# A change to a kernel

A Trainium2 kernel in raw Bass. Each change is traced through the code before it is run; then its result is given, and at the end why.

## The inputs

The reference program's inputs, by name, type and shape:

~~~text
x: float32 [1, 4096, 512]
ctx_1024: float32 [1, 3202, 512]
g_xattn: float32 [1]
g_ffn: float32 [1]
L0_xattn_w_sim: float32 [1536]
L0_xattn_b_sim: float32 [1]
L0_xattn_W_qv: float32 [2048, 512]
L0_xattn_b_qv: float32 [512]
L0_ffn_w_router: float32 [512, 8]
L0_ffn_b_router: float32 [8]
L0_ffn_w1: float32 [8, 512, 2048]
L0_ffn_b1: float32 [8, 2048]
L0_ffn_w2: float32 [8, 2048, 512]
L0_ffn_b2: float32 [8, 512]
~~~

## The kernel

This version passes the check below. Parts that the changes do not touch are left out, as marked.

~~~python
from contextlib import ExitStack
import concourse.bass as bass
from concourse import mybir
ALU = mybir.AluOpType
ACT = mybir.ActivationFunctionType
F32 = mybir.dt.float32
F16 = mybir.dt.float16
I32 = mybir.dt.int32
U32 = mybir.dt.uint32
AX = mybir.AxisListType
RMAX = bass.bass_isa.ReduceOp.max
P = 128
# ... lines 13 to 18 left out
EARLY = 30000
SMALL = 51700
NEVER = -1e30
class Steps:
    def __init__(self, eng, sem, call, per, start=0):
        self.eng, self.sem, self.per, self.n = eng, sem, per, 0
        self.base = call * per + start
    def step(self, instruction):
        instruction.then_inc(self.sem, 1)
        self.n += 1
        assert self.n <= self.per
    def wait(self):
        self.eng.wait_ge(self.sem, self.base + self.n)
# ... lines 32 to 34 left out
def apart(eng, passed):
    eng.sem_inc(passed, 1)
# ... lines 37 to 40 left out
def cutter(arena):
    off = [0]
    def take(shape, dtype, at=None):
        n = 1
        for s in shape:
            n *= s
        words = n * (2 if dtype == F16 else 4) // 4
        a = off[0] if at is None else at
        if at is None:
            off[0] += words
        assert a + words <= arena.shape[1], (a + words, arena.shape)
        v = arena[:, a:a + words]
        if dtype != F32:
            v = v.bitcast(dtype)
        names = "abcdef"[:len(shape)]
        if len(shape) > 1:
            v = v.rearrange(f"p ({' '.join(names)}) -> p {' '.join(names)}",
                            **{names[i]: shape[i] for i in range(1, len(shape))})
        return v
    return take, off
class ExpertWeights:
    CH = 8
    SK = 6
    def __init__(self, nc, st, arena, at, w1, b1, w2):
        def sem(name):
            return st.enter_context(nc.semaphore(name))
        self.w1, self.b1, self.w2 = w1, b1, w2
        self.E, self.D, self.F = E, D, F = w1.shape
        self.KD, self.KF = D // P, F // P
        take, _ = cutter(arena[:, at:])
        self.w1s = take([2, self.KD * F], F16)
# ... lines 72 to 85 left out
        D, F, KF = self.D, self.F, self.KF
# ... lines 87 to 109 left out
    def scales(self, dve, u, second):
        s = Steps(dve, self.s_step, u, self.SK)
        mw, wp2, hp2, hb = self.mw, self.wp2, self.hp2, self.hb
        dve.wait_ge(self.mx_all, u + 1)
        s.link(dve.tensor_scalar(mw, mw, TINY, None, ALU.max))
        s.link(dve.tensor_scalar(wp2.bitcast(I32), mw.bitcast(I32), EXPONENT, None, ALU.bitwise_and))
        if second:
            s.step(dve.tensor_scalar(self.s2.bitcast(I32), wp2.bitcast(I32), -1, float((254 + TOP) << 23),
                                     ALU.mult, ALU.add))
            s.link(dve.tensor_scalar(self.inv2, wp2, hp2[:, 0:1], 2.0 ** (-2 * TOP), ALU.mult, ALU.mult))
            s.n += 2
            dve.sem_inc(self.s_step, 2)
        else:
            s.step(dve.tensor_scalar(self.s1.bitcast(I32), wp2.bitcast(I32), -1, float((254 + TOP) << 23),
                                     ALU.mult, ALU.add))
            s.link(dve.scalar_tensor_tensor(out=hb, in0=mw, scalar=float(self.D), in1=self.mb, op0=ALU.mult,
                                            op1=ALU.add))
            s.link(dve.tensor_scalar(hp2.bitcast(I32), hb.bitcast(I32), EXPONENT, None, ALU.bitwise_and))
            dve.tensor_scalar(self.inv1, wp2, 2.0 ** -TOP / LN_SCALE, None, ALU.mult)
            s.link(dve.tensor_scalar(self.sh.bitcast(I32), hp2.bitcast(I32), -1, float((254 + TOP) << 23),
                                     ALU.mult, ALU.add))
    def split(self, second):
        return (self.w2s, self.s2) if second else (self.w1s, self.s1)
    def high_part(self, act, u, c, second):
# ... lines 134 to 137 left out
        act.mul(w[:, 0, c * n:(c + 1) * n], self.raw[:, c * n:(c + 1) * n], sc[:, 0:1]).then_inc(self.s_hi, 1)
# ... lines 139 to 141 left out
        dve.wait_ge(self.s_hi, self.CH * u + c + 1)
        dve.scalar_tensor_tensor(out=w[:, 1, c * n:(c + 1) * n], in0=self.raw[:, c * n:(c + 1) * n],
                                 scalar=sc[:, 0:1], in1=w[:, 0, c * n:(c + 1) * n], op0=ALU.mult,
                                 op1=ALU.subtract).then_inc(self.s_lo, 1)
class MergeOperands:
    def __init__(self, nc, st, arena, at, NB, w_qv, b_qv, g_x, g_f, w_r, b_r, hc):
        def sem(name):
            return st.enter_context(nc.semaphore(name))
        self.w_qv, self.b_qv, self.g_x, self.g_f, self.w_r, self.b_r, self.hc = w_qv, b_qv, g_x, g_f, w_r, b_r, hc
        self.D = D = w_qv.shape[1]
        self.KD = KD = D // P
# ... lines 153 to 167 stand in the diff
        self.mx = take([5], F32)
        self.u, self.up2, self.sig, self.rp2, self.rsc = (take([1], F32) for _ in range(5))
        self.sc3 = take([3], F32)
        self.cY, self.cR, self.tx, self.tf, self.rw = (take([1], F32) for _ in range(5))
        self.gx, self.gf = take([1], F32), take([1], F32)
        self.hcn = take([KD], F32)
        self.t1 = take([2], F32)
        self.w_loaded = [sem(f"w_loaded_{n}") for n in range(4)]
        self.p_loaded, self.mx_done, self.mx_router, self.mx_all, self.prep, self.w_hi, self.w_lo, self.t_done = (
            sem(s) for s in ("p_loaded", "mx_done", "mx_router", "mx_all", "prep", "w_hi", "w_lo", "t_done"))
        self.f_loaded = [sem("f_loaded_0"), sem("f_loaded_1")]
        self.x_loaded = [sem("x2_loaded_0"), sem("x2_loaded_1")]
        self.y_done = sem("y_done")
    def load_feats(self, sp, feats, b, v):
        sp.dma_start_transpose(self.ft[v].rearrange("p f s k i -> p (f s k) i"),
                               feats[bass.ds(b * 256, 256)].rearrange("i f s d -> i (f s d)"))\
            .then_inc(self.f_loaded[v], 16)
    def load_x(self, sp, x, b, v):
        sp.dma_start(self.x2[v], x[bass.ds(b * 256, 256), :].rearrange("(q p) d -> p q d", p=P))\
            .then_inc(self.x_loaded[v], 16)
    def load_small(self, sp):
        sp.dma_start(self.bqb, self.b_qv.partition_broadcast(P)).then_inc(self.p_loaded, 16)
        sp.dma_start(self.brb, self.b_r.partition_broadcast(P)).then_inc(self.p_loaded, 16)
        sp.dma_start(self.gx, self.g_x.partition_broadcast(P)).then_inc(self.p_loaded, 16)
        sp.dma_start(self.gf, self.g_f.partition_broadcast(P)).then_inc(self.p_loaded, 16)
# ... lines 193 to 199 stand in the diff
        if n:
# ... lines 201 to 207 stand in the diff
        dve.tensor_reduce(self.mx[:, 4:5], self.wr.rearrange("p k e -> p (k e)"), AX.X, ALU.max,
                          apply_absolute_value=True).then_inc(self.mx_router, 1)
    def reduce_max(self, pool):
        pool.wait_ge(self.mx_router, 1)
        pool.wait_ge(self.mx_done, 4)
        pool.partition_all_reduce(self.mx, self.mx, P, RMAX).then_inc(self.mx_all, 1)
    def scales(self, dve):
        mx, t1, u, up2, sig, sc3 = self.mx, self.t1, self.u, self.up2, self.sig, self.sc3
# ... lines 216 to 222 stand in the diff
        s.link(dve.scalar_tensor_tensor(out=t1[:, 1:2], in0=mx[:, 2:3], scalar=32.0, in1=mx[:, 1:2],
                                        op0=ALU.mult, op1=ALU.max))
        s.link(dve.scalar_tensor_tensor(out=u, in0=t1[:, 1:2], scalar=cinv, in1=t1[:, 0:1],
                                        op0=ALU.mult, op1=ALU.max))
        s.link(dve.tensor_scalar(up2.bitcast(I32), u.bitcast(I32), EXPONENT, None, ALU.bitwise_and))
        s.link(dve.tensor_scalar(sig.bitcast(I32), up2.bitcast(I32), -1, float((254 + TOP) << 23),
                                 ALU.mult, ALU.add))
        s.step(dve.tensor_scalar(sc3[:, 0:1], sig, 1 / LN_SCALE, None, ALU.mult))
        s.step(dve.tensor_scalar(sc3[:, 1:2], sig, cinv, None, ALU.mult))
        s.step(dve.tensor_scalar(sc3[:, 2:3], sig, cinv, 32.0, ALU.mult, ALU.mult))
        self.scaled = self.steps = s.n
    def router_scale(self, dve):
        mx, t1, rp2, rsc, wr, wrs = self.mx, self.t1, self.rp2, self.rsc, self.wr, self.wrs
        s = Steps(dve, self.prep, 0, 40)
        s.n = self.steps
        s.link(dve.tensor_scalar(t1[:, 0:1], mx[:, 4:5], TINY, None, ALU.max))
        s.link(dve.tensor_scalar(rp2.bitcast(I32), t1[:, 0:1].bitcast(I32), EXPONENT, None, ALU.bitwise_and))
        s.step(dve.tensor_scalar(self.cR, rp2, 2.0 ** -TOP / LN_SCALE, None, ALU.mult))
        s.link(dve.tensor_scalar(rsc.bitcast(I32), rp2.bitcast(I32), -1, float((254 + TOP) << 23),
                                 ALU.mult, ALU.add))
        s.link(dve.tensor_scalar(wrs[:, :, 0, :], wr, rsc[:, 0:1], None, ALU.mult))
        s.step(dve.scalar_tensor_tensor(out=wrs[:, :, 1, :], in0=wr, scalar=rsc[:, 0:1], in1=wrs[:, :, 0, :],
                                        op0=ALU.mult, op1=ALU.subtract))
# ... lines 246 to 251 stand in the diff
    def fold_part(self, dve, k):
        s = Steps(dve, self.prep, 0, 40)
# ... lines 254 to 263 stand in the diff
        dve.wait_ge(self.t_done, 2)
        s.step(dve.tensor_scalar(self.cY, self.up2, self.tx[:, 0:1], 2.0 ** -TOP, ALU.mult, ALU.mult))
        s.step(dve.tensor_scalar(self.bqb, self.bqb, self.tx[:, 0:1], None, ALU.mult))
    def gates(self, act):
# ... lines 268 to 287 stand in the diff
    D = x.shape[1]
    KD = D // P
    NI, J = x.shape[0], ctx.shape[0]
    IB = 256
    NB = NI // IB
    QT = IB // P
    U = NI // P
    JT = -(-J // P)
    FT = mg.FT
    JR = J - (JT - 1) * P
    TC = 4
    CW = TC * P
    NC = -(-J // CW)
    TILES = [(TC * c, min(TC * c + TC, JT)) for c in range(NC)]
    COLS = [(CW * c, min(CW * c + CW, J)) for c in range(NC)]
    NPAIR = JT // 2
    LAST = NC - 1
    XR = 4
    BLANKS = 3
    FIRST = ((0, 1, 2, 3, 5, 7, 8), (4, 6, 9, 10, 11, 12, 13))
    assert TILES[LAST][1] - TILES[LAST][0] == 2 and JT == 2 * NPAIR
# ... lines 309 to 314 stand in the diff
    w1b = take([D], F32)
    row0 = take([D], F32)
    assert off[0] == mg.scores
    S = take([2, J + -J % 4], F32)
    assert off[0] >= mg.end
    at = off[0]
    ctxN = take([JT, 2, D], F16)
    raw = take([JT, D], F32, at + 4 * D)
    at = off[0]
    PT = take([LAST, 2 * TC, P], F16)
    junk = take([CW * TC], F16, at + 4 * D)
    PTl = take([3, P], F16)
    stage = take([2, 2, CW], F16)
    stl = take([3, P], F16)
    xs = take([XR, QT, D], F32)
    feat = take([2, 2, 2, D], F16)
# ... lines 331 to 334 left out
    ew, ewt = take([U], F32), take([QT], F32)
# ... lines 336 to 352 left out
    psT = [ps[:, 6 + n, :].bitcast(F16).rearrange("p (k i) -> p k i", i=P) for n in range(2)]
    psQ = ps[:, 3, :].bitcast(F16).rearrange("p (k i) -> p k i", i=P)
    psY_first = ps[:, 2:4, :]
    psX, psH = ps[:, 0, 0:P], ps[:, 1, 0:KD + 1]
    def sem(name):
        return st.enter_context(nc.semaphore(name))
# ... lines 359 to 366 left out
    x_loaded, ln_step, ln_sd, ln_hi, ln_lo, e_out = (sem(s) for s in ("x_loaded", "ln_step", "ln_sd", "ln_hi", "ln_lo",
                                                                      "e_out"))
    ew_made, ew_step = sem("ew_made"), sem("ew_step")
    row_step, row_hi, q0_done, q0_ready = (sem(s) for s in ("row_step", "row_high", "q0_done", "q0_ready"))
    q_turned = [sem(f"q_turned_{q}") for q in range(QT)]
    qk_done, scores_ready, max_done, m_step, exp_done, hi_done, p_ready, l_step, av_done = (
        sem(s) for s in ("qk_done", "scores_ready", "max_done", "m_step", "exp_done", "hi_done", "p_ready",
                         "l_step", "av_done"))
    pt_turned = [sem(f"pt_turned_{c}") for c in range(NC)]
    acc_step, f_hi, f_lo = (sem(s) for s in ("acc_step", "f_hi", "f_lo"))
    f_out = [sem(f"f_out_{v}") for v in range(2)]
    hc_step, hc_w, top_done, hc_all, f_ready, hc_done = (sem(s) for s in (
        "hc_step", "hc_w", "top_done", "hc_all", "f_ready", "hc_done"))
    rows_blank = sem("rows_blank")
    sp_passed, dve_passed = sem("sp_passed"), sem("dve_passed")
    mg.f_lo, mg.f_all = f_lo, 2 * U
# ... lines 383 to 388 stand in the diff
    def xrow(b, q):
        return xs[:, bass.ds(b % XR, 1), q, :].rearrange("p o d -> p (o d)")
    def sync(sp):
        def load_x(b):
            if not isinstance(b, int) or b:
                sp.wait_ge(x_loaded, 16 * b)
                apart(sp, sp_passed)
            sp.dma_start(xs[:, bass.ds(b % XR, 1)].rearrange("p o q d -> p (o q) d"),
                         x[bass.ds(b * IB, IB), :].rearrange("(q p) d -> p q d", p=P)).then_inc(x_loaded, 16)
        def load_ctx(c):
            a, z = TILES[c]
# ... lines 400 to 406 left out
        def turn_q(u, q):
            sp.wait_ge(row_step, RK * (u + 1))
# ... lines 409 to 411 left out
            sp.dma_start_transpose(qT[:, q], qh[:, q].rearrange("p s d -> p (s d)")).then_inc(q_turned[q], 16)
# ... lines 413 to 422 left out
                sp.dma_start_transpose(PTl, stl.rearrange("p n j -> p (n j)")).then_inc(pt_turned[c], 16)
        def store_e(b):
            sp.wait_ge(ln_lo, QT * (b + 1))
            apart(sp, sp_passed)
            sp.dma_start(feats[bass.ds(b * IB, IB), 0].rearrange("(q p) s d -> p q (s d)", p=P),
                         eh.rearrange("p q s d -> p q (s d)")).then_inc(e_out, 16)
        def store_f(u, par):
            sp.wait_ge(f_lo, 2 * u + 2)
            apart(sp, sp_passed)
            sp.dma_start(feats[bass.ds(u * P, P), 1:3].rearrange("p f s d -> p (f s d)"),
                         feat[:, par].rearrange("p f s d -> p (f s d)")).then_inc(f_out[par], 16)
# ... lines 434 to 447 stand in the diff
                    store_e(1)
                if c == 3 and loads:
                    if not first:
                        sp.wait_ge(acc_step, 2 * (u - 2))
                        apart(sp, sp_passed)
                    load_x(b + 2)
                if c == 4 and not first:
                    store_f(u - 3, 1)
                if c == 5 and norms:
                    store_e(b + 1)
            if piece is not None:
                blank_rows(*piece)
            if last:
                load_first()
            for c in range(NC):
                if not last:
                    turn_p(u, c)
                if c == 3 and norms:
# ... lines 466 to 471 stand in the diff
                sp.wait_ge(f_out[v], 16 * (U // 2))
            mg.load_feats(sp, feats, 0, 0)
            mg.load_x(sp, x, 0, 0)
            sp.wait_ge(p_ready, NC * U)
            mg.load_feats(sp, feats, 1, 1)
            mg.load_x(sp, x, 1, 1)
        for v in range(2):
            sp.sem_inc(f_out[v], 16)
        load_x(0)
        sp.dma_start(w23b, w_sim[D:3 * D].rearrange("(n d) -> n d", n=2).partition_broadcast(P))\
            .then_inc(w23_loaded, 16)
# ... lines 483 to 493 left out
        for j in range(TC, JT):
            turn_ctx(j)
        load_x(2)
        turn_q(2, 0)
        store_e(0)
        for c in range(NC):
            turn_p(0, c)
        mg.load_small(sp)
        turn_q(3, 1)
        sp.wait_ge(made, 8)
        body(1, first=True, piece=(0, 1))
# ... lines 505 to 511 stand in the diff
        for v in range(2):
            sp.wait_ge(f_out[v], 16 * (U // 2 + 1))
    def gpsimd(pool):
        pool.memset(zero, 0.0).then_inc(made, 1)
        pool.memset(lneps, LN_EPS / LN_SCALE ** 2).then_inc(made, 1)
        pool.memset(onesf, 1.0).then_inc(made, 1)
        pool.memset(stl, 0.0).then_inc(made, 1)
        pool.memset(identf, 0.0).then_inc(made, 1)
        pool.memset(raw[:, JT - 1, :], 0.0).then_inc(tail_zero, 1)
        pool.wait_ge(made, 5)
        pool.affine_select(out=identf, in_=identf, compare_op=ALU.not_equal, fill=1.0, base=0,
# ... lines 523 to 527 left out
        mg.reduce_max(pool)
    def vector(dve):
# ... lines 530 to 565 left out
        def query_rows(u, b, q, row, at):
            s = Steps(dve, row_step, u, RK, at)
# ... lines 568 to 574 left out
        def query_lo(u, q, row):
            dve.wait_ge(row_hi, u + 1)
            dve.tensor_tensor(qh[:, q, 1, :], row, qh[:, q, 0, :], ALU.subtract).then_inc(row_step, 1)
# ... lines 578 to 614 left out
        def tail_low():
            low = slice(COPIES[1], COPIES[1] + JR)
            dve.wait_ge(ct_turned[LAST], 32)
            dve.tensor_copy(ctxN[low, JT - 1, 0, :], ctxN[low, JT - 1, 1, :]).then_inc(c_tail, 1)
# ... lines 619 to 626 left out
        def low(u, par, c):
            dve.wait_ge(hi_done, NC * u + c + 1)
            p = slot(par, c)
            if c < LAST:
                dve.scalar_tensor_tensor(out=stage[:, c % 2, 1, :], in0=p, scalar=pscale[:, c:c + 1],
                                         in1=stage[:, c % 2, 0, :], op0=ALU.mult, op1=ALU.subtract)\
                   .then_inc(p_ready, 1)
            else:
                dve.scalar_tensor_tensor(out=stl[:, 1, :], in0=p[:, 0:P], scalar=pscale[:, c:c + 1],
                                         in1=stl[:, 0, :], op0=ALU.mult, op1=ALU.subtract)
                dve.scalar_tensor_tensor(out=stl[:, 2, COPIES[2]:COPIES[2] + JR], in0=p[:, P:P + JR],
                                         scalar=pscale[:, c:c + 1], in1=stl[:, 2, 0:JR], op0=ALU.mult,
                                         op1=ALU.subtract).then_inc(p_ready, 1)
# ... lines 640 to 668 left out
        def output_lows(u, q):
            for n, v in enumerate((hq, ehs)):
                dve.wait_ge(f_hi, 2 * u + n + 1)
                dve.tensor_tensor(feat[:, q, n, 1, :], v, feat[:, q, n, 0, :], ALU.subtract).then_inc(f_lo, 1)
        def half(b, i, first=False, last=False, norms=True):
            u = 2 * b + i
            par, old = i, 1 - i
            ob = b if i else b - 1
            for c in range(NC):
                if not last:
                    chunk_max(NC * u + c, par, c)
                if not (last and i):
                    low(u - 1, old, c)
                if c == 0 and not (last and i):
                    pool_top(u - 1, ob, old)
                if norms and i and c in (2, 5):
# ... lines 685 to 690 stand in the diff
                    for k in range(KD):
                        mg.fold_part(dve, k)
                if c == 2:
                    if not (first and not i):
                        output_lows(u - 3, old)
                    if not (last and i):
                        pool_rows(u - 1, ob, old)
                if norms and not i:
                    if c == 2:
                        norm_stats(b + 1)
                    if c == 3:
# ... lines 702 to 704 left out
                    if c == 5:
                        norm_weight(b + 1)
                if first and not i:
                    if c == 0:
                        norm_lo(1)
                    if c == 1:
                        norm_weight(1)
                if norms and i and c in (0, 3):
                    query_rows(2 * b + 2 + c // 3, b + 1, c // 3, row0, 0)
                if last and not i:
                    if c == 4:
# ... lines 716 to 725 stand in the diff
                row_max(u, par, NC * (u + 1))
        def total_top():
            s = Steps(dve, hc_all, 0, 4)
            dve.wait_ge(top_done, 1)
            s.link(dve.tensor_reduce(gtop, psX, AX.X, ALU.max))
            s.step(dve.tensor_scalar(ngt, gtop, -1.0, None, ALU.mult))
        def total_weight():
            dve.wait_ge(f_ready, 1)
            dve.tensor_tensor(fw, f, wt, ALU.mult).then_inc(hc_all, 1)
        def total_rows():
            dve.wait_ge(hc_done, 1)
# ... lines 737 to 806 left out
        low(0, 0, 0)
        chunk_max(FIRST[1][2], 1, 2)
        low(0, 0, 1)
        chunk_max(FIRST[1][3], 1, 3)
        low(0, 0, 2)
        chunk_max(FIRST[1][4], 1, 4)
        low(0, 0, 3)
        query_rows(3, 1, 1, row0, 0)
        chunk_max(FIRST[1][5], 1, 5)
        low(0, 0, 4)
        chunk_max(FIRST[1][6], 1, 6)
        row_max(1, 1, 2 * NC)
        low(0, 0, 5)
        query_lo(3, 1, row0)
        low(0, 0, 6)
        pool_top(0, 0, 0)
        value_scale()
        pool_rows(0, 0, 0)
        row_sum(0, 0)
        half(1, 0, first=True)
        half(1, 1, first=True)
        with dve.Fori(2, NB - 1) as b:
            half(b, 0)
            half(b, 1)
        for i in range(2):
# ... lines 832 to 839 stand in the diff
        output_lows(U - 1, 1)
    def scalar(act):
        def squares(c):
            a, z = TILES[c]
            act.wait_ge(ctx_loaded[c], 16)
            if c == LAST:
                act.wait_ge(tail_loaded, 16 * len(COPIES))
            if c:
                act.wait_ge(c_sum, c)
            act.activation(junk[:, 0:(z - a) * D], raw[:, a:z, :].rearrange("p j d -> p (j d)"), ACT.Square,
                           accum_out=csum[:, c:c + 1]).then_inc(c_sum, 1)
# ... lines 851 to 856 left out
        def query_high(u, q, row, ready):
            act.wait_ge(row_step, ready)
            if not isinstance(u, int) or u >= 4:
                act.wait_ge(q_turned[q], 8 * (u - q) - 16)
# ... lines 861 to 865 left out
        def norm_hi(b):
            if not isinstance(b, int) or b:
                act.wait_ge(e_out, 16 * b)
# ... lines 869 to 871 left out
        def scores(n, bank, par, c, freed=None):
# ... lines 873 to 905 left out
        def output_highs(u, q):
            for n, v in enumerate((hq, ehs)):
# ... lines 908 to 911 left out
        def half(b, i, first=False, last=False, norms=True):
            u = 2 * b + i
            par, old = i, 1 - i
            for c in range(NC):
                if not last:
                    scores(NC * u + c, c % 4, par, c, NC * (u - 2) + c + 1)
                if not (last and i):
                    probabilities(u - 1, old, c)
                if c == 1 and not (last and i):
                    pool_weight(u - 1)
                if c == 2 and not (first and not i):
                    output_highs(u - 3, old)
                if norms and not i:
                    if c == 3:
                        norm_sd(b + 1)
                    if c == 4:
                        norm_hi(b + 1)
                if norms and i and c in (1, 4):
# ... lines 930 to 939 stand in the diff
            act.wait_ge(hc_all, 2)
            act.activation(f, tz[:, 0:1], ACT.Exp, bias=ngt[:, 0:1]).then_inc(f_ready, 1)
        act.wait_ge(made, 4)
        act.activation(warm, zero, ACT.Sqrt, bias=lneps[:, 0:1], scale=1.0)
        norm_sd(0)
        squares(0)
        query_high(0, 0, rowbuf[0], 2)
        squares(1)
        split_high(0)
        squares(2)
        split_high(1)
# ... lines 951 to 962 left out
        scores(FIRST[0][0], 0, 0, 0)
# ... lines 964 to 966 left out
        scores(FIRST[0][1], 1, 0, 1)
        split_high(10)
        split_high(11)
        scores(FIRST[0][2], 2, 0, 2)
        norm_sd(1)
        scores(FIRST[0][3], 3, 0, 3)
        split_high(12)
        scores(FIRST[1][0], 0, 1, 0)
        query_high(2, 0, row0, RK * 2 + 2)
        scores(FIRST[0][4], 1, 0, 4)
        scores(FIRST[1][1], 2, 1, 1)
        norm_hi(0)
        scores(FIRST[0][5], 3, 0, 5)
        scores(FIRST[0][6], 0, 0, 6)
        scores(FIRST[1][2], 1, 1, 2)
# ... lines 982 to 984 left out
        scores(FIRST[1][3], 2, 1, 3)
        scores(FIRST[1][4], 3, 1, 4)
        probabilities(0, 0, 2)
        scores(FIRST[1][5], 0, 1, 5)
        scores(FIRST[1][6], 1, 1, 6)
        probabilities(0, 0, 3)
        probabilities(0, 0, 4)
        probabilities(0, 0, 5)
        query_high(3, 1, row0, RK * 3 + 2)
        probabilities(0, 0, 6)
        pool_weight(0)
        half(1, 0, first=True)
        half(1, 1, first=True)
        with act.Fori(2, NB - 1) as b:
            half(b, 0)
            half(b, 1)
        for i in range(2):
# ... lines 1002 to 1010 stand in the diff
        def sums(c):
            pe.wait_ge(c_sum, c + 1)
            if c >= 2:
                pe.wait_ge(g_step, GK * (c - 2) + 1)
            pe.matmul(psN[c % 2][:, c:c + 1], onesf, csum[:, c:c + 1], start=True, stop=True).then_inc(n_done, 1)
        def turn(j):
            pe.wait_ge(c_lo, j // 2 + 1)
            if j >= 2:
                pe.wait_ge(ct_out[j % 2], j // 2)
            for s in range(2):
                for k in range(KD):
                    mm = pe.transpose(psT[j % 2][:, s * KD + k, :], ctxN[:, j, s, k * P:(k + 1) * P], ident)
            mm.then_inc(ct_done, 1)
        def turn_query(q, out):
            pe.wait_ge(row_step, 2 * QT + q + 1)
# ... lines 1026 to 1029 left out
        def first_scores(q, c):
# ... lines 1031 to 1035 left out
            scores(n % 4, q, c)
        def scores(bank, q, c):
# ... lines 1038 to 1044 left out
        def products(u, q, c, first=False):
            pe.wait_ge(pt_turned[c], 16 * (u + 1))
            if c == 0 and not first:
# ... lines 1048 to 1057 left out
        def half(b, i, first=False, last=False):
            u = 2 * b + i
            for c in range(NC):
                if not last:
                    if c == 0:
                        pe.wait_ge(q_turned[i], 16 * b)
                    pe.wait_ge(scores_ready, NC * u + c - 1)
                    scores(c % 4, i, c)
                if first and not i and c == LAST:
                    pe.wait_ge(c_tail, 1)
                products(u - 2, i, c, first)
                if last and not i and c == 4:
                    pe.wait_ge(hc_step, HK * U)
                    pe.wait_ge(scores_ready, NC * U)
                    pe.matmul(psX, tz[:, 0:1].broadcast_to([P, P]), identf, start=True, stop=True).then_inc(top_done, 1)
                if last and i and c == 2:
# ... lines 1074 to 1113 left out
        half(1, 0, first=True)
        half(1, 1, first=True)
# ... lines 1116 to 1118 left out
        for i in range(2):
            half(NB, i, last=True)
        pe.wait_ge(scores_ready, NC * U)
        for q in range(QT):
            mg.merge(pe, q, psY_first)
        pe.wait_ge(acc_step, 2 * U)
    return sync, gpsimd, vector, scalar, tensor
def merge_and_route(nc, st, ps, arena, cst, x, feats, rows, x1_out, mg, ew):
    D = x.shape[1]
    KD = D // P
    NI = x.shape[0]
    IB = 256
    NB, QT = NI // IB, IB // P
# ... lines 1132 to 1134 left out
    FT = mg.FT
# ... lines 1136 to 1138 left out
    assert ew.CH == 8 and LAST == 5
    FAR = 8192.0
    take, _ = cutter(arena[:, mg.end:EARLY])
    Wt = mg.Wt
    ft, x2 = mg.ft, mg.x2
    xn = take([QT, D], F32)
    row = [take([QT, ROW], F32) for _ in range(3)]
    halves = [r.bitcast(F16) for r in row]
    xT = take([QT, 2, KD, P], F16)
# ... lines 1148 to 1156 left out
    mask = take([QT, E], F16)
# ... lines 1158 to 1162 left out
    tri, ones = take([P], F16), take([P], F16)
    trif = take([P], F32)
    ident = cst["ident"]
    bqb, brb, wrs, cY, cR, tf = mg.bqb, mg.brb, mg.wrs, mg.cY, mg.cR, mg.tf
    psY, psY_first = [ps[:, 0:2, :], ps[:, 6:8, :]], ps[:, 2:4, :]
    psR = [ps[:, n, :].bitcast(F16).rearrange("p (c i) -> p c i", i=P) for n in (2, 5)]
# ... lines 1169 to 1171 left out
    def sem(name):
        return st.enter_context(nc.semaphore(name))
    made, start = sem("made2"), sem("start")
    f_loaded, x_loaded = mg.f_loaded, mg.x_loaded
    x_stored = [sem("x1_stored_0"), sem("x1_stored_1")]
    y_done = mg.y_done
# ... lines 1178 to 1181 left out
    sp_passed, dve_passed, pool_passed = (sem(f"{e}_passed_2") for e in ("sp", "dve", "pool"))
# ... lines 1183 to 1185 left out
    RK = R1 + 20 + QT
    RB = RK * (NB - 1)
    RQ1, RQ = 9, 9 + 21
    def sync(sp):
        sp.dma_start(ew.b1n, ew.b1.rearrange("e (f p) -> (e f) p", p=P)).then_inc(ew.b1_loaded, 16)
        def store(b, v, n):
            sp.wait_ge(y_step, YK * b + 2 * QT)
            apart(sp, sp_passed)
            sp.dma_start(x1_out[bass.ds(b * IB, IB), :].rearrange("(q p) d -> p q d", p=P), x2[v])\
# ... lines 1195 to 1198 left out
        with sp.Fori(0, NB // 2 - 1) as n:
            for v in range(2):
                sp.wait_ge(y_done, QT * (2 * n + v + 1))
                apart(sp, sp_passed)
                mg.load_feats(sp, feats, 2 * n + v + 2, v)
# ... lines 1204 to 1206 left out
                mg.load_x(sp, x, 2 * n + v + 2, v)
        store(NB - 2, 0, NB // 2 - 1)
        sp.wait_ge(y_step, YB + 9)
        sp.dma_start(x1_out[(NB - 1) * IB:NB * IB, :].rearrange("(q p) d -> p q d", p=P), x2[1])\
            .then_inc(x_stored[1], 16)
        sp.wait_ge(x_stored[1], 16 * (NB // 2))
    def gpsimd(pool):
        pool.wait_ge(mg.f_lo, mg.f_all)
# ... lines 1215 to 1234 left out
        def send_block(n, v):
            pool.wait_ge(r_step, RK * (2 * n + v + 1))
# ... lines 1237 to 1253 left out
    def vector(dve):
        def y_part(b, v, q, first=False):
            s = Steps(dve, y_step, b, YK)
            s.n = 2 * q
            s.link(dve.tensor_tensor(x2[v][:, q, :], x2[v][:, q, :], bqb, ALU.add))
            dve.wait_ge(y_done, QT * b + q + 1)
            s.step(dve.scalar_tensor_tensor(out=x2[v][:, q, :], in0=(psY_first if first else psY[v])[:, q, :], scalar=cY[:, 0:1],
                                            in1=x2[v][:, q, :], op0=ALU.mult, op1=ALU.add))
        def norm_part(b, v, n):
# ... lines 1263 to 1265 left out
            for q in range(QT):
                s.step(dve.bn_stats(stats[:, q, :], x2[v][:, q, :]))
# ... lines 1268 to 1273 left out
            for q in range(QT):
                s.step(dve.tensor_scalar(xn[:, q, :], x2[v][:, q, :], mv[:, q, 0:1], rs[:, q:q + 1],
# ... lines 1276 to 1279 left out
            assert s.n == YK
        def route_1(base, qs, ready):
            s = Steps(dve, r_step, 0, RK, base)
            n = qs.stop - qs.start
            dve.wait_ge(logits, ready)
# ... lines 1285 to 1302 left out
        def route_2(s, c, qs, v, exps, free, passed):
            n = qs.stop - qs.start
            info = row[v][:, qs, D:D + 4]
            first, last = qs.start, qs.stop - 1
# ... lines 1307 to 1311 left out
            s.step(dve.tensor_copy(base[:, first, :], count))
# ... lines 1313 to 1318 left out
            for q in range(first + 1, last + 1):
                s.link(dve.tensor_tensor(base[:, q, :], base[:, q - 1, :], psK[:, QT + q - 1, :], ALU.add))
            s.step(dve.tensor_tensor(count, base[:, last, :], psK[:, QT + last, :], ALU.add))
# ... lines 1322 to 1337 left out
        def route_1_of(c):
            s = route_1(RK * c, slice(0, QT), c + 1)
            assert s.n == R1
        def route_2_of(c, v, n):
            s = Steps(dve, r_step, c, RK)
            s.n = R1
            s = route_2(s, bass.ds(c * QT, QT), slice(0, QT), v, c + 1, n + 1, c + 1)
            assert s.n == RK, (s.n, RK)
        def route_1_last(q):
            s = route_1(RB + RQ * q, slice(q, q + 1), NB + q)
            assert s.n == RQ1
        def route_2_last(q):
            s = Steps(dve, r_step, 0, RK, RB + RQ * q)
            s.n = RQ1
            s = route_2(s, slice((NB - 1) * QT + q, (NB - 1) * QT + q + 1), slice(q, q + 1), 2, NB + q, None, NB + q)
            assert s.n == RQ, (s.n, RQ)
        def pre_last():
            s = Steps(dve, y_step, NB - 1, YK + 1)
            for q in range(QT):
                s.step(dve.tensor_tensor(x2[1][:, q, :], x2[1][:, q, :], bqb, ALU.add))
        def rows_last(q):
# ... lines 1359 to 1362 left out
            s.link(dve.scalar_tensor_tensor(out=x2[1][:, q, :], in0=psY[1][:, q, :], scalar=cY[:, 0:1],
                                            in1=x2[1][:, q, :], op0=ALU.mult, op1=ALU.add))
            s.link(dve.bn_stats(stats[:, q, :], x2[1][:, q, :]))
            apart(dve, dve_passed)
            s.step(dve.bn_aggr(mv[:, q, :], stats[:, q, :]))
        def norm_last(q):
# ... lines 1369 to 1372 left out
            s.step(dve.tensor_scalar(xn[:, q, :], x2[1][:, q, :], mv[:, q, 0:1], rs[:, q:q + 1],
# ... lines 1374 to 1383 left out
        def body(b, v, n, routed=2):
            dve.wait_ge(x_loaded[v], 16 * (n + 1))
            if routed == 2:
                route_2_of(b - 2, v, n - 1)
            y_part(b, v, 0, not routed)
            if routed:
                route_1_of(b - 1)
            y_part(b, v, 1, not routed)
            norm_part(b, v, n)
        body(0, 0, 0, routed=0)
# ... lines 1394 to 1400 left out
        body(1, 1, 0, routed=1)
        with dve.Fori(1, NB // 2 - LAST) as n:
            body(2 * n, 0, n)
            body(2 * n + 1, 1, n)
        dve.wait_ge(ew.en_made, 2)
        for n in range(NB // 2 - LAST, NB // 2):
            for v in range(2):
                if 2 * n + v == NB - 1:
                    break
                body(2 * n + v, v, n)
# ... lines 1411 to 1415 left out
                if m == 4:
                    ew.scales(dve, 0, False)
# ... lines 1418 to 1432 left out
    def scalar(act):
        def body(b, v, n, routed=True):
            if routed:
                c = b - 1
                for q in range(QT):
                    act.wait_ge(turned, QT * c + q + 1)
                    act.copy(xT[:, q].rearrange("p s k i -> p (s k) i"), psR[q]).then_inc(xt_ready, 1)
                act.wait_ge(r_step, RK * c + 3 + 2 * QT)
                act.activation(ex, lgx, ACT.Exp).then_inc(e_done, 1)
            act.wait_ge(y_step, YK * b + 4 * QT)
            act.activation(sd, mv[:, :, 1], ACT.Sqrt, bias=lneps[:, 0:1], scale=1 / LN_SCALE ** 2)\
               .then_inc(sd_done, 1)
            act.wait_ge(row_free[v], n + 1)
            for q in range(QT):
                act.wait_ge(y_step, YK * b + 4 * QT + 2 + q)
                act.copy(halves[v][:, q, 0:D], xn[:, q, :]).then_inc(hi_done, 1)
# ... lines 1449 to 1460 left out
        def tail():
# ... lines 1462 to 1464 left out
            act.wait_ge(r_step, RK * (NB - 2) + 3 + 2 * QT)
# ... lines 1466 to 1472 left out
        body(0, 0, 0, routed=False)
        body(1, 1, 0)
        with act.Fori(1, NB // 2 - LAST) as n:
            body(2 * n, 0, n)
            body(2 * n + 1, 1, n)
        for n in range(NB // 2 - LAST, NB // 2):
            for v in range(2):
                if 2 * n + v == NB - 1:
                    break
                body(2 * n + v, v, n)
# ... lines 1483 to 1486 left out
    def tensor(pe):
        def merge(b, v, q, k0, k1, old=True):
            if old and k0 == 0:
                pe.wait_ge(y_step, YK * (b - 2) + 2 * q + 2)
            for k in range(k0, k1):
                for s, r in ((0, 0), (0, 1), (1, 0)):
                    mm = pe.matmul(psY[v][:, q, :], ft[v][:, k // KD, s, k % KD, q * P:(q + 1) * P], Wt[:, k, r, :],
                                   start=(k + s + r == 0), stop=(k == FT - 1 and s == 1))
            if k1 == FT:
# ... lines 1496 to 1517 left out
        def counts(c):
            pe.wait_ge(r_step, RK * c + R1)
# ... lines 1520 to 1530 left out
        def body(b, v, n, old=True):
            pe.wait_ge(f_loaded[v], 16 * (n + 1))
            merge(b, v, 0, 0, 6, old)
            if old:
                counts(b - 2)
            merge(b, v, 0, 6, FT, old)
            if not old:
                pe.wait_ge(ew.b1_loaded, 16)
                pe.transpose(psB, ew.b1n, cst["identf"]).then_inc(ew.b1_turned, 1)
            turn_rows(b - 1, 1 - v)
            merge(b, v, 1, 0, 6, old)
            router(b - 1)
            merge(b, v, 1, 6, FT, old)
        def last_body():
# ... lines 1545 to 1550 left out
            merge(b, 1, 0, 9, FT)
# ... lines 1552 to 1559 left out
            merge(b, 1, 1, 10, FT)
# ... lines 1561 to 1564 left out
        body(1, 1, 0, old=False)
        with pe.Fori(1, NB // 2 - 1) as n:
            body(2 * n, 0, n)
            body(2 * n + 1, 1, n)
        body(NB - 2, 0, NB // 2 - 1)
        last_body()
    return sync, gpsimd, vector, scalar, tensor, sent
def experts(nc, st, ps, arena, cst, ew, b2, rows, out, sent, rows_sent):
    E, D, F, KD, KF, CH, SK = ew.E, ew.D, ew.F, ew.KD, ew.KF, ew.CH, ew.SK
# ... lines 1574 to 1578 left out
    take, off = cutter(arena[:, :EARLY])
    hT = take([KF, 2, CAP], F16)
    XT = take([2, KD, CAP], F16, off[0] + -off[0] % 16)
    off[0] += -off[0] % 16 + KD * CAP
    info = take([ST, 4], F32)
    h32 = [take([CAP], F32) for _ in range(2)]
    w2s = ew.w2s = take([2, KF * D], F16)
# ... lines 1586 to 1594 left out
    def sem(name):
        return st.enter_context(nc.semaphore(name))
# ... lines 1597 to 1603 left out
    def sync(sp):
# ... lines 1605 to 1607 left out
        def turn_rows(e):
            for h in range(2):
                sp.dma_start_transpose(XT.rearrange("p s k c -> p (s k) c")[:, :, h * HALF:(h + 1) * HALF],
                                       rows[bass.ds(e * CAP + h * HALF, HALF), 0:D].bitcast(F16))\
# ... lines 1612 to 1651 left out
    def vector(dve):
# ... lines 1653 to 1665 left out
        def layer_1(e, first=False):
            for f in range(KF):
                n = e * KF + f
                if f == 14 and not first:
# ... lines 1670 to 1673 left out
                if f == 5:
                    ew.scales(dve, 2 * e + 1, True)
# ... lines 1676 to 1680 left out
        def layer_2(e, more=True):
            for t in range(ST):
# ... lines 1683 to 1690 left out
                if more:
# ... lines 1692 to 1694 left out
                    if t == 2:
                        ew.scales(dve, 2 * e + 2, False)
# ... lines 1697 to 1701 left out
        layer_1(0, first=True)
# ... lines 1703 to 1707 left out
    def scalar(act):
        def layer_1(e):
            for f in range(KF):
# ... lines 1711 to 1719 left out
                act.mul(hT[:, f, 0, :], h32[f % 2], sh[:, 0:1]).then_inc(h_hi, 1)
                if 5 <= f < 5 + CH:
                    ew.high_part(act, 2 * e + 1, f - 5, True)
        def layer_2(e, more=True):
            for t in range(ST):
# ... lines 1725 to 1731 left out
                act.mul(oa[t % 2], o32[t % 2], al[1][:, t:t + 1]).then_inc(o_scaled, 1)
# ... lines 1733 to 1771 left out
def gated_layer(nc, x, ctx, g_x, g_f, w_sim, b_sim, w_qv, b_qv, w_r, b_r, w1, b1, w2, b2, out):
    x, ctx, out = (a.rearrange("o n d -> (o n) d") for a in (x, ctx, out))
    NI, D = x.shape
# ... lines 1775 to 1777 left out
    with ExitStack() as st:
        def sbuf(name, shape, dtype):
            return st.enter_context(nc.sbuf_tensor(name, shape, dtype))[:]
        arena = sbuf("arena", [P, 52400], F32)
        cst = {"ident": sbuf("ident", [P, P], F16), "identf": sbuf("identf", [P, P], F32),
# ... lines 1783 to 1786 left out
        feats = nc.dram_tensor("feats", [NI, 3, 2, D], F16, kind="Internal").ap()
        rows = nc.dram_tensor("rows", [E * CAP, ROW], F32, kind="Internal").ap()
        mg = MergeOperands(nc, st, arena, SMALL, NI // 256, w_qv, b_qv, g_x, g_f, w_r, b_r, hc)
        sp_1, pool_1, dve_1, act_1, pe_1 = attention(nc, st, ps, arena[:, :SMALL], cst, x, ctx, w_sim, b_sim, feats,
                                                    rows, hc, mg)
        ew = ExpertWeights(nc, st, arena, EARLY, w1, b1, w2)
        sp_2, pool_2, dve_2, act_2, pe_2, sent = merge_and_route(nc, st, ps, arena, cst, x, feats, rows, out, mg, ew)
# ... lines 1794 to 1837 left out
~~~

## The check

Each version is built for the chip and then run in the instruction-level simulator with its race detector on. The run must end, and the outputs must be finite and agree with the reference within bounds. A version can fail by a data race, a semaphore race, a deadlock, NaN or inf, wrong values, a read of memory that it has not written, or a refusal by the build. The simulator fills memory that was never written with NaN and refuses most reads of bytes that still belong to an earlier tile.

## Change 1, to the kernel above

~~~diff
--- before.py
+++ after.py
@@ -153,15 +153,17 @@
         self.FT = FT = 3 * KD
         E = w_r.shape[1]
         take, off = cutter(arena)
-        self.W = take([4 * KD, D], F32)
         self.Wt = take([FT, 2, D], F16)
+        late = take([2 * KD, D], F32)
         self.ft, self.x2 = [None] * 2, [None] * 2
-        for v in range(2):
-            self.ft[v] = take([3, 2, KD, 256], F16)
-            self.x2[v] = take([2, D], F32)
-            if v == 0:
-                self.scores = off[0]
+        self.ft[0], self.x2[0] = take([3, 2, KD, 256], F16), take([2, D], F32)
+        self.queries = off[0]
+        early = take([2 * KD, D], F32)
+        self.scores = off[0]
+        self.ft[1], self.x2[1] = take([3, 2, KD, 256], F16), take([2, D], F32)
         self.end = off[0]
+        self.W = [early[:, 0:KD, :], early[:, KD:2 * KD, :], late[:, 0:KD, :], late[:, KD:2 * KD, :]]
+        self.ORDER = tuple(range(KD, FT)) + tuple(range(KD))
         take, _ = cutter(arena[:, at:])
         self.bqb, self.brb = take([D], F32), take([E], F32)
         self.wr, self.wrs = take([KD, E], F32), take([KD, 2, E], F16)
@@ -193,7 +195,7 @@
         sp.dma_start(self.wr, self.w_r.rearrange("(k p) e -> p k e", p=P)).then_inc(self.p_loaded, 16)
     def load_weights(self, eng, n):
         part = slice(n * self.KD, (n + 1) * self.KD)
-        eng.dma_start(self.W[:, part, :], self.w_qv.rearrange("(c p) d -> p c d", p=P)[:, part, :])\
+        eng.dma_start(self.W[n], self.w_qv.rearrange("(c p) d -> p c d", p=P)[:, part, :])\
            .then_inc(self.w_loaded[n], 16)
     def sum_part(self, act, n):
         act.wait_ge(self.w_loaded[n], 16)
@@ -201,7 +203,7 @@
             act.wait_ge(self.mx_done, n)
         size = self.KD * self.D
         act.activation(self.Wt.rearrange("p c s d -> p (c s d)")[:, 0:size],
-                       self.W.rearrange("p c d -> p (c d)")[:, n * size:(n + 1) * size], ACT.Abs,
+                       self.W[n].rearrange("p c d -> p (c d)"), ACT.Abs,
                        accum_out=self.mx[:, n:n + 1]).then_inc(self.mx_done, 1)
     def max_router(self, dve):
         dve.wait_ge(self.p_loaded, 80)
@@ -216,7 +218,6 @@
         cinv = self.hc["ctx_inv"]
         dve.wait_ge(self.mx_all, 1)
         s = Steps(dve, self.prep, 0, 40)
-        s.n = self.steps
         s.link(dve.scalar_tensor_tensor(out=t1[:, 0:1], in0=mx[:, 3:4], scalar=32.0, in1=mx[:, 0:1],
                                         op0=ALU.mult, op1=ALU.add))
         s.link(dve.tensor_scalar(t1[:, 0:1], t1[:, 0:1], 1 / LN_SCALE, TINY, ALU.mult, ALU.max))
@@ -246,6 +247,7 @@
         self.steps = s.n
     def fold_hc(self, dve):
         s = Steps(dve, self.prep, 0, 40)
+        s.n = self.steps
         s.link(dve.reciprocal(self.rw, self.hc["wtot"]))
         s.link(dve.tensor_scalar(self.hcn, self.hc["hc"], self.rw[:, 0:1], 1 / LN_SCALE, ALU.mult, ALU.mult))
         self.steps = s.n
@@ -254,10 +256,10 @@
         s.n = self.steps
         dve.wait_ge(self.w_loaded[0], 16)
         dve.wait_ge(self.w_loaded[3], 16)
-        s.step(dve.scalar_tensor_tensor(out=self.W[:, k, :], in0=self.W[:, 3 * self.KD + k, :],
-                                        scalar=self.hcn[:, k:k + 1], in1=self.W[:, k, :], op0=ALU.mult,
+        s.step(dve.scalar_tensor_tensor(out=self.W[0][:, k, :], in0=self.W[3][:, k, :],
+                                        scalar=self.hcn[:, k:k + 1], in1=self.W[0][:, k, :], op0=ALU.mult,
                                         op1=ALU.add))
-        self.steps = s.n
+        self.folded = self.steps = s.n
     def factors(self, dve):
         s = Steps(dve, self.prep, 0, 40)
         s.n = self.steps
@@ -268,20 +270,22 @@
         act.wait_ge(self.p_loaded, 80)
         act.activation(self.tx, self.gx, ACT.Tanh).then_inc(self.t_done, 1)
         act.activation(self.tf, self.gf, ACT.Tanh).then_inc(self.t_done, 1)
-    def high(self, act, k, ready):
-        act.wait_ge(self.prep, ready)
-        act.mul(self.Wt[:, k, 0, :], self.W[:, k, :], self.sc3[:, k // self.KD:k // self.KD + 1]).then_inc(self.w_hi, 1)
+    def high(self, act, n):
+        k = self.ORDER[n]
+        act.wait_ge(self.prep, self.scaled if k >= self.KD else self.folded)
+        act.mul(self.Wt[:, k, 0, :], self.W[k // self.KD][:, k % self.KD, :], self.sc3[:, k // self.KD:k // self.KD + 1]).then_inc(self.w_hi, 1)
     def merge(self, pe, q, out):
         pe.wait_ge(self.f_loaded[0], 16)
-        for k in range(self.FT):
-            pe.wait_ge(self.w_lo, k + 1)
+        for n, k in enumerate(self.ORDER):
+            pe.wait_ge(self.w_lo, n + 1)
             for s, r in ((0, 0), (0, 1), (1, 0)):
                 mm = pe.matmul(out[:, q, :], self.ft[0][:, k // self.KD, s, k % self.KD, q * P:(q + 1) * P],
-                               self.Wt[:, k, r, :], start=(k + s + r == 0), stop=(k == self.FT - 1 and s == 1))
+                               self.Wt[:, k, r, :], start=(n + s + r == 0), stop=(n == self.FT - 1 and s == 1))
         mm.then_inc(self.y_done, 1)
-    def low(self, dve, k):
-        dve.wait_ge(self.w_hi, k + 1)
-        dve.scalar_tensor_tensor(out=self.Wt[:, k, 1, :], in0=self.W[:, k, :],
+    def low(self, dve, n):
+        k = self.ORDER[n]
+        dve.wait_ge(self.w_hi, n + 1)
+        dve.scalar_tensor_tensor(out=self.Wt[:, k, 1, :], in0=self.W[k // self.KD][:, k % self.KD, :],
                                  scalar=self.sc3[:, k // self.KD:k // self.KD + 1],
                                  in1=self.Wt[:, k, 0, :], op0=ALU.mult, op1=ALU.subtract).then_inc(self.w_lo, 1)
 def attention(nc, st, ps, arena, cst, x, ctx, w_sim, b_sim, feats, rows, hc_out, mg):
@@ -309,6 +313,7 @@
     take, off = cutter(arena)
     ctxT = take([2 * KD, JT * P], F16)
     qT = take([QT, 2 * KD, P], F16)
+    assert off[0] == mg.queries
     qh = take([QT, 2, D], F16)
     eh = take([QT, 2, D], F16)
     w23b = take([2, D], F32)
@@ -383,6 +388,7 @@
     LK, EK = 3 * QT + 1, QT + 1
     RK, MK, GK, HK = 3, 2, 4, 7
     COPIES = (0, 32, 64)
+    AHEAD = 5
     UNIT0 = FIRST[0][LAST] + 1
     def slot(par, c):
         return S[:, par, COLS[c][0]:COLS[c][1]]
@@ -434,14 +440,21 @@
         def blank_rows(t, n):
             sp.dma_start(rows.rearrange("(t p) c -> p t c", p=P)[:, bass.ds(t, n), :], bcast(blank, n))\
                 .then_inc(rows_blank, 16)
-        def body(b, first=False, last=False, norms=True, loads=True, piece=None):
+        def load_early(n):
+            if n == 0:
+                for q in range(QT):
+                    sp.wait_ge(q_turned[q], 16 * NB)
+                sp.wait_ge(row_step, RK * U)
+                sp.wait_ge(e_out, 16 * NB)
+            mg.load_weights(sp, n)
+        def body(b, first=False, last=False, norms=True, loads=True, piece=None, early=False):
             u = 2 * b
             for c in range(NC):
                 turn_p(u - 1, c)
-                if last and 1 <= c < 5:
+                if last and c in (1, 2):
                     if c == 1:
                         sp.wait_ge(qk_done, NC * U)
-                    mg.load_weights(sp, c - 1)
+                    mg.load_weights(sp, c + 1)
                 if c == 1 and not first and not last:
                     turn_q(u + 1, 1)
                 if c == 2 and first:
@@ -466,6 +479,8 @@
                     turn_q(u + 2, 0)
                 if c == 4:
                     store_f(u - 2, 0)
+                if early and c in (1, 3):
+                    load_early(c // 2)
         def load_first():
             sp.wait_ge(e_out, 16 * NB)
             for v in range(2):
@@ -505,7 +520,7 @@
         with sp.Fori(2, NB - 2) as b:
             body(b, piece=(BLANKS * b - BLANKS * 2 + 1, BLANKS))
         body(NB - 2, loads=False, piece=(BLANKS * (NB - 4) + 1, BLANKS))
-        body(NB - 1, norms=False, loads=False)
+        body(NB - 1, norms=False, loads=False, early=True)
         sp.wait_ge(rows_blank, 16 * (NB - 2))
         body(NB, last=True, norms=False, loads=False)
         store_f(U - 1, 1)
@@ -685,6 +700,10 @@
                     query_lo(2 * b + 2 + c // 3, c // 3, row0)
                 if c == 1 and not (first and not i):
                     outputs(u - 3, b - 1 if i else b + XR - 2, old)
+                if last and i and c == 1:
+                    mg.scales(dve)
+                    for n in range(AHEAD):
+                        mg.low(dve, n)
                 if last and i and c == 2:
                     total_rows()
                     mg.fold_hc(dve)
@@ -716,10 +735,8 @@
                         total_top()
                     if c == 5:
                         total_weight()
-                    if c == 6:
+                    if c == 2:
                         mg.max_router(dve)
-                if last and i and c == 3:
-                    mg.scales(dve)
             if not (last and i):
                 row_sum(u - 1, old)
             if not last:
@@ -832,8 +849,8 @@
             half(NB - 1, i, norms=False)
         for i in range(2):
             half(NB, i, last=True, norms=False)
-        for k in range(FT):
-            mg.low(dve, k)
+        for n in range(AHEAD, FT):
+            mg.low(dve, n)
         mg.router_scale(dve)
         mg.factors(dve)
         outputs(U - 1, NB - 1, 1)
@@ -930,10 +947,8 @@
                     query_high(2 * b + 2 + c // 3, c // 3, row0, RK * (2 * b + 2 + c // 3) + 2)
                 if last and not i and c == 5:
                     total_weight()
-                if last and not i and c >= 4:
-                    mg.sum_part(act, c - 4)
-                if last and i and c == 0:
-                    mg.sum_part(act, 3)
+                if last and not i and c in (0, 1, 4, 5):
+                    mg.sum_part(act, c if c < 2 else c - 2)
                 if first and not i and c == 0:
                     norm_hi(1)
         def total_weight():
@@ -1002,9 +1017,9 @@
             half(NB - 1, i, norms=False)
         for i in range(2):
             half(NB, i, last=True, norms=False)
-        for k in range(FT):
-            mg.high(act, k, mg.scaled)
-            if k == 2:
+        for n in range(FT):
+            mg.high(act, n)
+            if n == 2:
                 mg.gates(act)
         output_highs(U - 1, 1)
     def tensor(pe):
~~~

### Trace

1. Diff inventory, in order.
 - `MergeOperands.__init__`: `W` becomes four parts. `early` holds `W[0]`, `W[1]`; `late` holds `W[2]`, `W[3]`. `Wt` moves to offset 0. New names are `queries`, `ORDER` and a new place for `scores`.
 - `load_weights`, `sum_part`: index `self.W[n]`; semaphores `w_loaded[n]`, `mx_done`.
 - `scales`: loses `s.n = self.steps`; `fold_hc` gains it (semaphore `prep`).
 - `fold_part`: `W[0]`, `W[3]`; sets `folded`.
 - `high`, `merge`, `low`: walk `ORDER` by position n; semaphores `w_hi`, `w_lo`.
 - `attention`: `assert off[0] == mg.queries`, `AHEAD = 5`.
 - `sync`: new `load_early`, waiting on `q_turned`, `row_step`, `e_out`; the last body loads parts 2 and 3 at c = 1, 2; `body(NB - 1, ..., early=True)`.
 - `vector`: `mg.scales` and five `mg.low` at c = 1 of the last half; `max_router` at c = 2; the remaining lows start at `AHEAD`.
 - `scalar`: `sum_part` at c in (0, 1, 4, 5) of the half with i = 0; `high(act, n)`.

2. Layout. `FIRST` lists 7 chunks per unit, so NC = 7, and the last has 2 tiles, so JT = 26. The gap from `queries` to `scores` is `early` = 2·KD·D words on one side and `qh` 2D + `eh` 2D + `w23b` 2D + `w1b` D + `row0` D = 8D on the other, so KD = 4, D = 512.
 Merge side: `Wt` 6144, `late` 4096 (to 10240), `ft[0]` 3072, `x2[0]` 1024, giving 14336. Attention side: `ctxT` 8·3328/2 = 13312, `qT` 1024, giving 14336. Both asserts hold; `early` ends at 18432 = `scores`. `end` is 22528 as before.

3. Who owned the bytes of `early`? `W[0]` (14336..16384) covers `qh` and `eh`. `W[1]` (16384..18432) covers `w23b`, `w1b`, `row0`. Readers of `qh` are the query transposes; among those of `eh` are the `store_e` DMAs. `load_early(0)` waits on `q_turned`, `row_step` at `RK * U` and `e_out` at `16 * NB`. The choice of semaphores matches the readers; the values need counting.

4. `e_out`: `store_e` runs for b = 0 (prologue), 1 (first body), then `store_e(b + 1)` while `norms`, up to b + 1 = NB-1. That is NB stores, 16·NB, the same value `load_first` waits for. Reachable.
 `row_step`: `turn_q(U-1, 1)` itself waits on `RK * U`. Reachable, and it comes earlier in the same SP stream.

5. `q_turned[q]`: the new line waits for `16 * NB` on both q. Which calls add to it? Only `turn_q` increments it, by 16.
 - q = 0: `turn_q(2, 0)` in the prologue, then `turn_q(u + 2, 0)` in bodies with `norms`, b = 1..NB-2, units 4..U-2. That makes 1 + (NB-2) = NB-1 turns.
 - q = 1: `turn_q(3, 1)` in the prologue, then `turn_q(u + 1, 1)` under `c == 1 and not first and not last`, b = 2..NB-1, units 5..U-1. Again NB-1 turns.
 The printed total is 16·(NB-1), short by 16.

6. Could units 0 and 1 also have been turned on this semaphore, in the unprinted prologue lines? The waits in the passing code answer it.
 PE: `pe.wait_ge(q_turned[i], 16 * b)` before the scores of u = 2b + i. For b = 1 it waits for 16 before reading unit 2's `qT`. If unit 0 had already contributed 16, that wait would be met before unit 2's transpose had landed; by the Trainium skill's DMA page only the full increment of that DMA says its data landed. So unit 2 brings the count from 0 to 16.
 ACT: `if not isinstance(u, int) or u >= 4: act.wait_ge(q_turned[q], 8 * (u - q) - 16)`. For u = 4, q = 0 this is 16, meaning unit 2's transpose has read `qh`; units 2 and 3 need no wait, since block 0 made no DMA transpose.
 PE also has `turn_query(q, out)` with `psQ`, `q0_done`, `q0_ready`, which turns block 0's queries on the tensor engine. All three agree: after block b the count is 16·b, and after the last block, NB-1, it is 16·(NB-1).

7. Can a later instruction supply the missing 16? SP executes its own stream in order. After `load_early(0)` in `body(NB - 1)` comes `body(NB, last=True, norms=False)`: `turn_q(u + 1, 1)` is excluded by `not last`, `turn_q(u + 2, 0)` by `norms`. In any case they would stand behind the wait. The only printed `sp.sem_inc` in this phase is on `f_out[v]`, not on `q_turned`.
 The wait on `q_turned[0]` therefore never passes.

8. Consequence by hand: SP stops in `body(NB - 1)`, second loop, c = 1. `turn_p(U-2, 2)` is never issued, so PE stops at `pt_turned[2]` ≥ 16·(U-1) in `products`. ACT stops at the latest in `sum_part(0)` on `w_loaded[0]`. No engine can advance SP.

9. `sum_part(0)` now writes `Wt` words 0..1024, over `ctxT`, without the `qk_done` wait of the late load. ACT issues it after the `scores` calls for all NC·U chunks. The wait inside `scores` is left out, though ACT is the engine that hands score banks back through `scores_ready`. Nothing printed shows a fault.

10. Late parts: SP waits on `qk_done` at c = 1 and loads part 2, then part 3 at c = 2. ACT needs them at c = 4 and 5, after `probabilities(U-1, ...)` for c = 0..4, which feeds `turn_p` 1 and 2. No cycle there.

11. `prep` numbering: `scales` now comes before `fold_hc`, so it starts at 0, and `fold_hc` continues from `self.steps`. `high` waits on `scaled` for k ≥ 4 and on `folded` for k < 4; `ORDER` puts 4..11 first, so positions 0..4 need only `scales`. DVE's early lows wait on `w_hi` 1..5. ACT reaches those highs after `output_highs(U-2)`, whose `outputs` DVE issues in the same c = 1 before `mg.scales`. This closes.

12. `merge`: `start` is true only at n = s = r = 0, and `stop` at position FT-1. Each q is one accumulation group, and its first matmul clears the bits, as the Trainium skill's PSUM page asks. `w_lo` is counted by position on both sides.

13. Weighing: the layout, scale numbering and ordering hold as far as printed. The count on `q_turned` is certain on every schedule: a wait for 16·NB against a final value of 16·(NB-1). The run is expected to hang in the sync queue during block NB-1, before any late access matters.

Verdict before the run: it deadlocks (chance of passing: 4 in 100).

### Result

The version deadlocked.

~~~text
DeadlockException: Deadlock detected!
simulate(): machine quiescent with 51 timeline(s) still parked — deadlock:
  core 0 I-2070: parked on SemWait { wait: SyncWait { sync_type: semaphore, id: 168, ant_name: Some("hi_done"), wait_mode: sem_ge_imm, wait_value: Some(215), wait_reg: None }, receive_overhead_ns: 7 }
  core 0 I-4650: parked on SemWait { wait: SyncWait { sync_type: semaphore, id: 174, ant_name: Some("pt_turned_2"), wait_mode: sem_ge_imm, wait_value: Some(496), wait_reg: None }, receive_overhead_ns: 4 }
  core 0 I-624: parked on SemWait { wait: SyncWait { sync_type: semaphore, id: 161, ant_name: Some("q_turned_0"), wait_mode: sem_ge_imm, wait_value: Some(256), wait_reg: None }, receive_overhead_ns: 0 }
[cut]
~~~

## Trying a fix

Step 5 already found this fault. The sync queue's line, parked on `q_turned_0` for 256, is `16 * NB` with NB = 16, while 15 turns give 240. The `pt_turned_2` wait for 496 is step 8's consequence. The message is cut. The repair tried here waits for 16·(NB - 1).

~~~diff
--- before.py
+++ after.py
@@ -444,5 +444,5 @@
             if n == 0:
                 for q in range(QT):
-                    sp.wait_ge(q_turned[q], 16 * NB)
+                    sp.wait_ge(q_turned[q], 16 * (NB - 1))
                 sp.wait_ge(row_step, RK * U)
                 sp.wait_ge(e_out, 16 * NB)
~~~

The last DMA turn of each q brings its semaphore to 240, and both turns are issued before `load_early(0)`, so the wait passes only after `qh` has been read. The other early waits are reachable. The new risk is a race: `W[1]` lands on `w23b`, `w1b` and `row0`, whose readers in left-out lines are likely covered by `row_step`, and `sum_part(0)` writes over `ctxT` relying on the left-out wait in `scores`. A pass is more likely than not. Chance of passing: 77 in 100.

The patched version passed the check.

The run confirms that a wait for 240 is reached and that no race or wrong value showed in the simulator; the patched version was not run on a chip. The patch cures the fault, adds no order beyond the readers of `qh`, and gives up no part of the change. The forecast guessed at left-out lines for the readers of `w23b`, `w1b` and `row0` and for the wait in `scores`. No other printed place needs mending.

## Why change 1 failed

A wait above all that is ever added never passes; the rule comes from the code. Before the change no weight load lay over `qh`: `W` covered only `ctxT`, behind the wait on `qk_done`, and `load_first` came later in the SP stream. A chip would hang too (not run); the Trainium skill's page on debugging hangs names unsatisfiable semaphore waits as a cause.

The trace in hindsight. Steps 5 and 6 decided it: 15 turns per q against a wait for 16.

Step 3 is incomplete in "Readers of `qh` are the query transposes": `query_lo` on DVE reads `qh` too, and its increment of `row_step` is among those that the wait for `RK * U` counts.

Step 7 is inexact in "The only printed `sp.sem_inc` in this phase is on `f_out[v]`": those increments stand in the prologue, before `load_x(0)`, and in the loop bodies `store_f` also increments `sp_passed` through `apart(sp, sp_passed)`. Neither touches `q_turned`, so the conclusion stands.

Step 6 inferred the left-out prologue from the PE and ACT waits; the hang at 256 and the pass at 240 agree with it. Step 9 leaned on the left-out wait in `scores`. The patched version keeps the layout, `ORDER` and `prep` numbering of steps 2, 11 and 12, and passed.

To carry over. When a prefetch gains a wait for "all" uses of a semaphore, count the increments from prologue to last body, and compare with the existing waits on it: a first block handled by another path leaves the total one step short.
